# A change to a kernel

A Trainium2 kernel in raw Bass. Each change is traced through the code before it is run; then its result is given, and at the end why.

## The inputs

From the reference program:

~~~python
kernel_name = 'mk_xattn_ffn_d1_seqx_r8_da9ce2'
~~~

The reference program's inputs, by name, type and shape:

~~~text
x: float32 [16, 64, 128]
ctx_1024: float32 [16, 64, 128]
L0_xattn_igate_kernel: float32 [384, 8]
L0_xattn_igate_bias: float32 [8]
L0_xattn_fgate_kernel: float32 [384, 8]
L0_xattn_fgate_bias: float32 [8]
L0_xattn_outnorm_weight: float32 [8, 16]
L0_ffn_g1: float32 [128]
L0_ffn_be1: float32 [128]
L0_ffn_mix_w: float32 [128, 128]
L0_ffn_mix_b: float32 [128]
L0_ffn_g2: float32 [128]
L0_ffn_be2: float32 [128]
L0_ffn_router_w: float32 [128, 8]
L0_ffn_w1: float32 [8, 128, 512]
L0_ffn_b1: float32 [8, 512]
L0_ffn_w2: float32 [8, 512, 128]
L0_ffn_b2: float32 [8, 128]
~~~

## The kernel

This version passes the check below. Parts that the changes do not touch are left out, as marked.

~~~python
from contextlib import ExitStack
import concourse.bass as bass
from concourse import mybir
ALU = mybir.AluOpType
ACT = mybir.ActivationFunctionType
AX = mybir.AxisListType
F32 = mybir.dt.float32
F32R = mybir.dt.float32r
BF16 = mybir.dt.bfloat16
B, S, E, NH = 16, 64, 128, 8
DH = E // NH
NT = B * S // 128
NX, F = 8, 512
FC = F // 128
# ... lines 15 to 20 stand in the diff
        self.engine, self.sem, self.n = engine, sem, 0
    def mark(self, instruction):
        instruction.then_inc(self.sem, 1)
        self.n += 1
    def wait(self):
        self.engine.wait_ge(self.sem, self.n)
    def then(self, instruction):
        self.mark(instruction)
        self.wait()
def build(nc, x, ctx_in, ig_k, ig_b, fg_k, fg_b, onorm_w, g1, be1, mix_w, mix_b, g2, be2,
          router_w, w1, b1, w2, b2, out):
    stack = ExitStack()
    with stack:
        def sb(name, shape, dt=F32):
            return stack.enter_context(nc.sbuf_tensor(name, shape, dt))
        def sem(name):
            return stack.enter_context(nc.semaphore(name))
        ident = sb("ident", [128, 128])
# ... lines 39 to 45 left out
        head_of_row = sb("head_of_row", [128, NH, 16])
        h8 = sb("h8", [128, NH])
# ... lines 48 to 54 stand in the diff
        x1 = comb_all[:, 0].rearrange("p (j e) -> p j e", e=E)
        cx = comb_all[:, 1].rearrange("p (j e) -> p j e", e=E)
        qn = comb_all[:, 2].rearrange("p (j e) -> p j e", e=E)
        q_t = comb_all[:, 3].rearrange("p (j b t) -> p j b t", b=2, t=S)
        k_m = comb_all[:, 4:6].rearrange("p a (j g b t) -> p (a j) g b t", g=2, b=2, t=S)
# ... lines 60 to 62 left out
        wq = sb("wq", [128, 2, 16])
        wc = sb("wc", [128, 2, 16])
        gbias = sb("gbias", [128, 16])
        onw = sb("onw", [128, E])
        vecs = sb("vecs", [36, 128])
        vecs_t = sb("vecs_t", [128, 36])
        mixw = sb("mixw", [128, E])
        mixb = sb("mixb", [1, E])
        rw = sb("rw", [128, NX])
        b2s = sb("b2s", [NX, E])
# ... lines 73 to 79 stand in the diff
        lnf = sb("lnf", [128, NT, NH])
        logf = sb("logf", [128, NT, NH])
        a_tok = sb("a_tok", [128, NT * NH])
        a_hi = sb("a_hi", [128, NT * NH], F32R)
# ... lines 84 to 90 left out
        topx_hi = sb("topx_hi", [128, NH, S], F32R)
        topx_lo = sb("topx_lo", [128, NH, S], F32R)
# ... lines 93 to 129 stand in the diff
        n2 = sb("n2", [128, TOK])
        n2_hi = sb("n2_hi", [128, TOK], F32R)
# ... lines 132 to 137 left out
        part = uc[:].rearrange("p a n -> p (a n)")
        acc = usq[:].rearrange("p a n -> p (a n)")
        base_b = nrow
        fin = y0
# ... lines 142 to 146 left out
        comb_dram = nc.dram_tensor("comb_dram", (NX, TOK), F32, kind="Internal").ap()
# ... lines 148 to 166 stand in the diff
        x1v = x1.rearrange("p j (g e) -> p j g e", g=2)
        cxv = cx.rearrange("p j (g e) -> p j g e", g=2)
        x2v = x.rearrange("(jp t) s e -> jp s t e", jp=2)
        outv = out.rearrange("(jp t) s e -> jp s t e", jp=2)
        def load_raw(eng, e, slot):
            if isinstance(e, int):
                a, b = w1[e], w2[e]
            else:
                a, b = w1[bass.ds(e, 1), :, :].squeeze(0), w2[bass.ds(e, 1), :, :].squeeze(0)
            eng.dma_start(raw[:, slot, 0:F], a).then_inc(ld_raw[slot], 16)
            eng.dma_start(raw[:, slot, F:2 * F].rearrange("p (c d) -> p c d", c=FC),
                          b.rearrange("(c p) d -> p c d", p=128)).then_inc(ld_raw[slot], 16)
        @blk.sync
        def _(sp):
# ... lines 181 to 186 stand in the diff
                                 kern.rearrange("(c g r) h -> r c g h", c=3, g=2)).then_inc(s["ld_gate"], 16)
            for n, bias in ((0, fg_b), (1, ig_b)):
                sp.dma_start(gbias[:, 8 * n:8 * n + 8],
# ... lines 190 to 202 stand in the diff
            sp.wait_ge(s["comb_out"], 16)
            for half in range(2):
                sp.dma_start(comb_all[:, 4 * half:4 * half + 4, :],
                             comb_dram[4 * half:4 * half + 4, :].rearrange("(a e) t -> a e t", a=1)
                             .to_broadcast([128, 4, TOK])).then_inc(s["comb_in"], 16)
            with sp.Fori(1, NX // 2) as i:
                for slot in range(2):
# ... lines 210 to 219 stand in the diff
            k.then(pool.memset(ident[:], 0.0))
            pool.affine_select(out=ident[:], in_=ident[:], compare_op=ALU.not_equal, fill=1.0, base=0,
                               pattern=[[-1, 128]], channel_multiplier=1).then_inc(s["c_ident"], 1)
# ... lines 223 to 227 left out
            pool.tensor_tensor(eye2[:], ident[:, 0:S], ident[:, S:128], ALU.add).then_inc(s["c_small"], 1)
# ... lines 229 to 232 left out
            k.then(pool.affine_select(out=e8[:], in_=e8[:], compare_op=ALU.is_ge, fill=0.0, base=0,
                                      pattern=[[-DH, NH]], channel_multiplier=1))
            k.then(pool.affine_select(out=e8[:], in_=e8[:], compare_op=ALU.is_ge, fill=0.0, base=DH - 1,
# ... lines 236 to 246 stand in the diff
            for b in range(2):
# ... lines 248 to 252 left out
            k.then(pool.affine_select(out=v, in_=v, compare_op=ALU.is_ge, fill=0.0, base=0,
# ... lines 254 to 279 stand in the diff
                                   ).then_inc(s["p_wlo"], 1)
            w_low(0, 0)
            w_low(1, 1)
            with pool.Fori(1, NX // 2) as i:
                for slot in range(2):
# ... lines 285 to 299 stand in the diff
            pv = ps[:, 2:4, :].rearrange("p a (j b t) -> p a j b t", j=4, b=2)
            for rh in range(2):
                for b in range(2):
# ... lines 303 to 308 stand in the diff
                               ACT.Copy).then_inc(s["a_q"], 1)
            act.wait_ge(s["c_v2zero"], 2)
# ... lines 311 to 330 left out
            def decay(j):
                act.wait_ge(s["t_l"], j + 1)
# ... lines 333 to 358 stand in the diff
                n, expert = 8 * i + g, 2 * i + g // FC
                first = isinstance(i, int)
                act.wait_ge(s["t_up"], n + 1)
                src = ps[:, 2 * (g % 2):2 * (g % 2) + 2, :].rearrange("p a n -> p (a n)")
                bias = b1_now[:, g // FC % 2, g % FC:g % FC + 1]
# ... lines 364 to 381 left out
                    hidden(i, g)
# ... lines 383 to 389 stand in the diff
            m.then_inc(s["v_small"], 1)
            dve.memset(ones_row[:], 1.0).then_inc(s["v_small"], 1)
# ... lines 392 to 395 left out
            for j in range(NT):
                dve.wait_ge(s["v_stats"], j + 1)
# ... lines 398 to 405 stand in the diff
            dve.wait_ge(s["ld_gate"], 96)
            dve.tensor_tensor(wc[:], wg[:, 1], wg[:, 2], ALU.add).then_inc(s["v_wc"], 1)
# ... lines 408 to 410 left out
            dve.memset(v2[:], 0.0).then_inc(s["c_v2zero"], 1)
            dve.wait_ge(s["c_v2zero"], 1)
# ... lines 413 to 418 stand in the diff
                j = ORDER[n]
                dve.wait_ge(s["a_q"], j // 4 + 1)
                dve.wait_ge(s["c_small"], 3)
                if n >= 4:
                    dve.wait_ge(s["t_qk"], n - 3)
                for rh in range(2):
                    rows = slice(64 * rh, 64 * rh + 64)
# ... lines 426 to 438 stand in the diff
            dve.wait_ge(s["t_cs"], 1)
# ... lines 440 to 447 left out
                dve.tensor_copy(a_hi[rows, :], a_blk[rows, b]).then_inc(s["v_ahl"], 1)
# ... lines 449 to 465 left out
            dve.tensor_tensor(m_full[:], ps[:, 7, 0:64], top_a[:], ALU.add).then_inc(s["v_m"], 1)
            def weigh(j):
                dve.wait_ge(s["t_qk"], j + 1)
                dve.wait_ge(s["a_dec"], j + 1)
                if j >= 2:
                    dve.wait_ge(s["t_pv"], j - 1)
                dve.tensor_tensor(cmat[:, j % 2].rearrange("p h s -> p (h s)"), ps[:, 2 + j % 2, :],
                                  dec[:, j % 2, :], ALU.mult).then_inc(s["v_c"], 1)
            def w_high(e, slot):
                dve.tensor_scalar(b1_now[:, slot, :], vecs_t[:, bass.ds(FC * e, FC)], 1.0, None, ALU.mult
                                  ).then_inc(s["v_b1"], 1)
                dve.wait_ge(ld_raw[slot], e_loaded(e, slot))
# ... lines 478 to 514 stand in the diff
                dve.wait_ge(s["ld_onw"], 16)
                k.then(dve.tensor_tensor(attw[:, h4], att[:, h4], onw[:, None, :].to_broadcast([128, 4, E]),
# ... lines 517 to 565 stand in the diff
            dve.tensor_reduce(rsm[:, 0], logits, axis=AX.X, op=ALU.max).then_inc(s["v_rt"], 1)
# ... lines 567 to 585 left out
            def h_low(g_base, g):
                n = g_base + g
                dve.wait_ge(s["a_hi"], n + 1)
                if not (isinstance(g_base, int) and n < 4):
# ... lines 590 to 601 stand in the diff
            h_low(0, 1)
            dve.memset(acc, 0.0).then_inc(s["v_comb_e"], 1)
            dve.wait_ge(s["t_b2"], NT)
            dve.tensor_tensor(base_b[:].rearrange("p t e -> p (t e)"), ps[:, 4:6, :].rearrange("p a n -> p (a n)"),
                              base[:].rearrange("p t e -> p (t e)"), ALU.add).then_inc(s["v_base"], 1)
# ... lines 607 to 633 stand in the diff
                dve.tensor_tensor(fin[:, h4], ps[:, half, :].rearrange("p (t e) -> p t e", e=E), base_b[:, h4],
                                  ALU.add).then_inc(s["v_fin"], 1)
        @blk.tensor
        def _(pe):
            pe.wait_ge(s["c_ident"], 1)
            pe.wait_ge(s["ld_ctx"], 48)
# ... lines 640 to 663 stand in the diff
                if n >= 2:
                    pe.wait_ge(s["v_c"], n - 1)
# ... lines 666 to 682 left out
            def values(n):
                j = ORDER[n]
# ... lines 685 to 691 stand in the diff
            pe.wait_ge(s["v_logf"], 1)
            pe.wait_ge(s["c_small"], 3)
# ... lines 694 to 699 stand in the diff
            pe.wait_ge(s["a_cblk"], 2)
            pe.wait_ge(s["a_vecs"], 1)
# ... lines 702 to 704 left out
            pe.wait_ge(s["v_topx"], 2)
            pe.wait_ge(s["v_ahl"], 4)
# ... lines 707 to 712 stand in the diff
            for jp in range(2):
                pe.matmul(ps[64 * jp:64 * jp + 64, 6, 128:192], m_full[:], iv[:, jp], start=True, stop=True
                          ).then_inc(s["t_em"], 1)
            log_decay(1)
            for j in range(NT):
# ... lines 718 to 720 left out
                if j + 2 < NT:
                    scores(j + 2)
# ... lines 723 to 747 stand in the diff
# ... lines 748 to 768 left out
            def down(g_base, g):
# ... lines 770 to 775 left out
                for half in range(2):
                    o = ps[:, bank + half, :]
                    cols = slice(512 * half, 512 * half + 512)
# ... lines 779 to 785 stand in the diff
# ... lines 786 to 812 left out
            with pe.Fori(1, NX // 2 - 1) as expert_pair:
                for g in range(8):
# ... lines 815 to 822 stand in the diff
# ... lines 823 to 839 left out
~~~

## The check

Each version is built for the chip and then run in the instruction-level simulator with its race detector on. The run must end, and the outputs must be finite and agree with the reference within bounds. A version can fail by a data race, a semaphore race, a deadlock, NaN or inf, wrong values, a read of memory that it has not written, or a refusal by the build. The simulator fills memory that was never written with NaN and refuses most reads of bytes that still belong to an earlier tile.

## Change 1, to the kernel above

~~~diff
--- before.py
+++ after.py
@@ -15,6 +15,8 @@
 TOK = B * S
 NEG = -1.0e30
 LOWEST = -3.0e38
+UW = DH + 2
+T_BANK, Z_BANK = (4, 0), (5, 2)
 ORDER = [jp * (NT // 2) + jh for jh in range(NT // 2) for jp in range(2)]
 class Steps:
     def __init__(self, engine, sem):
@@ -48,7 +50,6 @@
         e8 = sb("e8", [128, NH])
         e4 = sb("e4", [128, NH // 2])
         zeros = sb("zeros", [128, S])
-        minus_half = sb("minus_half", [128, 32])
         rank = sb("rank", [128, NX])
         ones_row = sb("ones_row", [1, 128])
         comb_all = sb("comb_all", [128, NX, TOK])
@@ -73,7 +74,8 @@
         stats = sb("stats", [128, NT, 6])
         mv = sb("mv", [128, NT, 2])
         rstd = sb("rstd", [128, NT])
-        v2 = sb("v2", [128, NT, NH, 2, DH + 1])
+        vsum = sb("vsum", [128, NT, NH])
+        v2 = sb("v2", [128, NT, NH, 2, UW])
         gates = sb("gates", [128, NT, 16])
         absf = sb("absf", [128, NT, NH])
         ef = sb("ef", [128, NT, NH])
@@ -93,37 +95,36 @@
         em = sb("em", [128, 4, 2, NH])
         dec = sb("dec", [128, 2, NH * S])
         cmat = sb("cmat", [128, 2, NH, S])
+        rs_in = sb("rs_in", [128, 7, 32])
+        rs_ln = sb("rs_ln", [128, 7, 32])
+        rs_0 = sb("rs_0", [128, 7, 32])
+        rs_h = sb("rs_h", [128, 7, 32])
+        rs_t = sb("rs_t", [128, 7, 32])
+        rs_q = sb("rs_q", [128, 7, 32])
         t1 = sb("t1", [128, 2, 32])
         nrm = sb("nrm", [128, 2, 32])
         rn = sb("rn", [128, 2, 32])
-        s16 = sb("s16", [128, 2, 32])
-        mu = sb("mu", [128, 2, 32])
         uc = sb("uc", [128, 2, 4 * E])
         usq = sb("usq", [128, 2, 4 * E])
         v16 = sb("v16", [128, 2, 32])
         rn2 = sb("rn2", [128, 2, 32])
         hv = sb("hv", [128, 2, 32])
-        hve = sb("hve", [128, 2, 32])
-        hr = sb("hr", [128, 2, 32])
         hf = sb("hf", [128, 2, 32])
+        hmean = sb("hmean", [128, 2, 32])
         h_f = sb("h_f", [128, 2, TOK])
         att = h_f[:, 0].rearrange("p (t e) -> p t e", e=E)
         attw = h_f[:, 1].rearrange("p (t e) -> p t e", e=E)
         x_mid = sb("x_mid", [128, NT, E])
         st1 = sb("st1", [128, NT, 6])
         mv1 = sb("mv1", [128, NT, 2])
-        ve1 = sb("ve1", [128, NT])
-        r1 = sb("r1", [128, NT])
-        r1sq = sb("r1sq", [128, NT])
-        vn = sb("vn", [128, NT])
-        r1b = sb("r1b", [128, NT])
+        r1 = sb("r1", [128, 2, 2, 4])
+        mr1 = sb("mr1", [128, 2, 4])
         y0 = sb("y0", [128, NT, E])
         nrow = sb("nrow", [128, NT, E])
         n_t = sb("n_t", [128, TOK])
         z = sb("z", [128, NT, E])
         st2 = sb("st2", [128, NT, 6])
         mv2 = sb("mv2", [128, NT, 2])
-        ve2 = sb("ve2", [128, NT])
         r2 = sb("r2", [128, NT])
         zn = sb("zn", [128, NT, E])
         base = sb("base", [128, NT, E])
@@ -148,19 +149,19 @@
         ps = stack.enter_context(nc.psum_tensor("ps", [128, 8, 512], F32))
         names = (
             "ld_x ld_ctx ld_gate ld_x2 ld_onw ld_vecs ld_mix ld_rw ld_raw0 ld_raw1 comb_out comb_in "
-            "out_done c_pool c_ident c_identr c_pick c_masks c_v2zero c_small c_blkzero c_kzero "
+            "out_done c_pool c_newt c_ident c_identr c_pick c_masks c_v2zero c_small c_blkzero c_kzero "
             "p_rstd p_head p_ln1 p_ln2 v_wq "
-            "v_stats v_q v_logf v_chain v_gates v_absf v_a v_ahl v_scan v_topx v_m v_qd v_c v_small v_h8 v_wc "
+            "v_stats v_rs v_vsum v_newton v_mr1 v_q v_logf v_chain v_gates v_absf v_a v_ahl v_scan v_topx v_m v_qd v_c v_small v_h8 v_wc "
             "v_rn v_uc v_v16 v_mv1 v_nrow v_mv2 v_zn v_n2lo v_rt v_comb v_lo v_comb_e v_whi v_b1 p_wlo v_base v_fin "
-            "a_k a_q a_v2 a_exp a_ln a_cblk a_em a_dec a_usq a_nt a_n2 a_rexp a_combt a_h a_hi a_vecs a_id "
+            "a_k a_q a_v2 a_exp a_ln a_cblk a_em a_dec a_usq a_rs a_y0 a_nt a_n2 a_rexp a_combt a_h a_hi a_vecs a_id "
             "t_ctx t_q t_gates t_cs t_at t_ct t_em t_vecs t_l t_qk t_pv t_nrow t_z t_n2 t_router t_combt t_b2 "
             "t_up t_down t_fin"
         ).split()
         s = {n: sem(n) for n in names}
         ld_raw = [s["ld_raw0"], s["ld_raw1"]]
         def u_half(half):
-            v = ps[:, 4 + 2 * half:6 + 2 * half, 0:2 * NH * (DH + 1)]
-            return v.rearrange("p j (c d) -> p j c d", d=DH + 1)
+            v = ps[:, 4 + 2 * half:6 + 2 * half, 0:2 * NH * UW]
+            return v.rearrange("p j (c d) -> p j c d", d=UW)
         blk = (stack.enter_context(nc.Block()))
         xv = x.rearrange("(j b) s (g e) -> b s j g e", b=2, g=2)
         cv = ctx_in.rearrange("(j b) s (g e) -> b s j g e", b=2, g=2)
@@ -181,6 +182,9 @@
             sp.dma_start(x1v[0:64], xv[0]).then_inc(s["ld_x"], 16)
             for g in range(2):
                 sp.dma_start(x1v[64:128, :, 1 - g], xv[1, :, :, g]).then_inc(s["ld_x"], 16)
+            sp.dma_start(cxv[0:64], cv[0]).then_inc(s["ld_ctx"], 16)
+            for g in range(2):
+                sp.dma_start(cxv[64:128, :, 1 - g], cv[1, :, :, g]).then_inc(s["ld_ctx"], 16)
             for half in range(2):
                 for n, kern in ((0, fg_k), (1, ig_k)):
                     sp.dma_start(wg[64 * half:64 * half + 64, :, :, 8 * n:8 * n + 8],
@@ -190,13 +194,16 @@
                              bias.rearrange("(a h) -> a h", a=1).to_broadcast([128, NH])).then_inc(s["ld_gate"], 16)
             for jp in range(2):
                 sp.dma_start(x2[64 * jp:64 * jp + 64], x2v[jp]).then_inc(s["ld_x2"], 16)
+            load_raw(sp, 0, 0)
+            sp.dma_start(vecs[0:32, :], b1.rearrange("e (c f) -> (e c) f", f=128)).then_inc(s["ld_vecs"], 16)
+            for n, v in enumerate((g1, be1, g2, be2)):
+                sp.dma_start(vecs[32 + n:33 + n, :], v.rearrange("(a n) -> a n", a=1)).then_inc(s["ld_vecs"], 16)
             sp.dma_start(onw[:], onorm_w.rearrange("h d -> (h d)").rearrange("(a n) -> a n", a=1)
                          .to_broadcast([128, E])).then_inc(s["ld_onw"], 16)
             sp.dma_start(mixw[:], mix_w).then_inc(s["ld_mix"], 16)
             sp.dma_start(mixb[:], mix_b.rearrange("(a n) -> a n", a=1)).then_inc(s["ld_mix"], 16)
             sp.dma_start(rw[:], router_w).then_inc(s["ld_rw"], 16)
             sp.dma_start(b2s[:], b2).then_inc(s["ld_rw"], 16)
-            load_raw(sp, 0, 0)
             load_raw(sp, 1, 1)
             sp.wait_ge(s["a_combt"], 2)
             sp.dma_start(comb_dram, comb_t[:]).then_inc(s["comb_out"], 16)
@@ -210,10 +217,12 @@
                     sp.wait_ge(s["v_whi"], 2 * i + slot - 1)
                     sp.wait_ge(s["p_wlo"], 2 * i + slot - 1)
                     load_raw(sp, 2 * i + slot, slot)
-            sp.wait_ge(s["v_fin"], 2)
-            for jp in range(2):
-                sp.dma_start(outv[jp], fin[64 * jp:64 * jp + 64]).then_inc(s["out_done"], 16)
-            sp.wait_ge(s["out_done"], 32)
+            for half in range(2):
+                h4 = slice(4 * half, 4 * half + 4)
+                sp.wait_ge(s["v_fin"], half + 1)
+                for jp in range(2):
+                    sp.dma_start(outv[jp, :, h4], fin[64 * jp:64 * jp + 64, h4]).then_inc(s["out_done"], 16)
+            sp.wait_ge(s["out_done"], 64)
         @blk.gpsimd
         def _(pool):
             k = Steps(pool, s["c_pool"])
@@ -236,11 +245,6 @@
                                       pattern=[[DH, NH]], channel_multiplier=-1))
             k.then(pool.tensor_scalar(e8[:], e8[:], DH ** -0.5, None, ALU.mult))
             pool.tensor_tensor(e4[:], e8[:, 0:4], e8[:, 4:8], ALU.add).then_inc(s["c_small"], 1)
-            pool.wait_ge(s["v_stats"], 2 * NT)
-            pool.wait_ge(s["v_small"], 4)
-            k.then(pool.tensor_scalar(rstd[:], mv[:, :, 1], 1e-5, None, ALU.add))
-            pool.tensor_tensor(rstd[:], rstd[:], minus_half[:, 0:NT], ALU.pow).then_inc(s["p_rstd"], 1)
-            pool.wait_ge(s["p_rstd"], 1)
             pool.affine_select(out=head_of_row[:], in_=head_of_row[:], compare_op=ALU.is_equal, fill=0.0, base=0,
                                pattern=[[-1, NH], [-NH, 16]], channel_multiplier=1).then_inc(s["c_masks"], 1)
             pool.wait_ge(s["c_masks"], 1)
@@ -254,26 +258,6 @@
                                       pattern=[[-NH, NT], [-64, 2], [0, S]], channel_multiplier=1))
             pool.affine_select(out=v, in_=v, compare_op=ALU.is_ge, fill=0.0, base=NH - 1,
                                pattern=[[NH, NT], [64, 2], [0, S]], channel_multiplier=-1).then_inc(s["c_pick"], 1)
-            for half in range(2):
-                pool.wait_ge(s["v_rn"], half + 1)
-                k.then(pool.tensor_tensor(rn2[:, half], rn[:, half], rn[:, half], ALU.mult))
-                pool.wait_ge(s["v_v16"], half + 1)
-                k.then(pool.tensor_tensor(hv[:, half], v16[:, half], rn2[:, half], ALU.mult))
-                k.then(pool.tensor_scalar(hve[:, half], hv[:, half], 1.0 / DH, 1e-6, ALU.mult, ALU.add))
-                k.then(pool.tensor_tensor(hr[:, half], hve[:, half], minus_half[:], ALU.pow))
-                pool.tensor_tensor(hf[:, half], hr[:, half], rn[:, half], ALU.mult).then_inc(s["p_head"], 1)
-                h4 = slice(4 * half, 4 * half + 4)
-                pool.wait_ge(s["v_mv1"], 8 * (half + 1))
-                k.then(pool.tensor_scalar(ve1[:, h4], mv1[:, h4, 1], 1e-5, None, ALU.add))
-                pool.tensor_tensor(r1[:, h4], ve1[:, h4], minus_half[:, 0:4], ALU.pow).then_inc(s["p_ln1"], 1)
-                pool.wait_ge(s["p_ln1"], 2 * half + 1)
-                k.then(pool.tensor_tensor(r1sq[:, h4], r1[:, h4], r1[:, h4], ALU.mult))
-                k.then(pool.tensor_tensor(vn[:, h4], mv1[:, h4, 1], r1sq[:, h4], ALU.mult))
-                k.then(pool.tensor_scalar(vn[:, h4], vn[:, h4], 1e-5, None, ALU.add))
-                pool.tensor_tensor(r1b[:, h4], vn[:, h4], minus_half[:, 0:4], ALU.pow).then_inc(s["p_ln1"], 1)
-                pool.wait_ge(s["v_mv2"], 8 * (half + 1))
-                k.then(pool.tensor_scalar(ve2[:, h4], mv2[:, h4, 1], 1e-5, None, ALU.add))
-                pool.tensor_tensor(r2[:, h4], ve2[:, h4], minus_half[:, 0:4], ALU.pow).then_inc(s["p_ln2"], 1)
             def w_low(e, slot):
                 pool.wait_ge(s["v_whi"], e + 1)
                 pool.tensor_tensor(w_lo[:, slot, :], raw[:, slot, :], w_hi[:, slot, :].bitcast(F32), ALU.subtract
@@ -285,15 +269,15 @@
                     w_low(2 * i + slot, slot)
         @blk.scalar
         def _(act):
-            act.dma_start(cxv[0:64], cv[0]).then_inc(s["ld_ctx"], 16)
-            for g in range(2):
-                act.dma_start(cxv[64:128, :, 1 - g], cv[1, :, :, g]).then_inc(s["ld_ctx"], 16)
-            act.dma_start(vecs[0:32, :], b1.rearrange("e (c f) -> (e c) f", f=128)).then_inc(s["ld_vecs"], 16)
-            for n, v in enumerate((g1, be1, g2, be2)):
-                act.dma_start(vecs[32 + n:33 + n, :], v.rearrange("(a n) -> a n", a=1)).then_inc(s["ld_vecs"], 16)
+            act.preload_act_table_set("natural_log_exp_and_others")
             act.wait_ge(s["c_ident"], 1)
             act.activation(ident_r[:], ident[:], ACT.Copy).then_inc(s["a_id"], 1)
             act.activation(ident_bf[:], ident[:], ACT.Copy).then_inc(s["a_id"], 1)
+            def rsqrt_guess(u, k, n):
+                act.wait_ge(s["v_rs"], k)
+                act.activation(rs_ln[:, u, 0:n], rs_in[:, u, 0:n], ACT.Ln).then_inc(s["a_rs"], 1)
+                act.wait_ge(s["a_rs"], 2 * k - 1)
+                act.activation(rs_0[:, u, 0:n], rs_ln[:, u, 0:n], ACT.Exp, scale=-0.5).then_inc(s["a_rs"], 1)
             act.wait_ge(s["t_ctx"], NT)
             act.wait_ge(s["c_kzero"], 1)
             kv = k_m.rearrange("p (a j) g b t -> p a j g b t", a=2)
@@ -303,6 +287,7 @@
                     for a in range(2):
                         act.activation(kv[64 * rh:64 * rh + 64, a, :, rh ^ b, b, :],
                                        pv[64 * rh:64 * rh + 64, a, :, b, :], ACT.Copy).then_inc(s["a_k"], 1)
+            rsqrt_guess(0, 1, NT)
             for a in range(2):
                 act.wait_ge(s["t_q"], 4 * (a + 1))
                 act.activation(q_t[:, 4 * a:4 * a + 4].rearrange("p j b t -> p (j b t)"), ps[:, a, :],
@@ -333,26 +318,43 @@
                 if j >= 2:
                     act.wait_ge(s["v_c"], j - 1)
                 act.activation(dec[:, j % 2, :], ps[:, j % 2, :], ACT.Exp).then_inc(s["a_dec"], 1)
-            for j in range(NT):
-                decay(j)
-                if j == 0:
+            def centred_squares(half):
+                act.wait_ge(s["v_uc"], half + 1)
+                act.activation(usq[:, half, :], uc[:, half, :], ACT.Square).then_inc(s["a_usq"], 1)
+            def first_norm(half):
+                act.wait_ge(s["v_mr1"], half + 1)
+                for i in range(4):
+                    act.activation(y0[:, 4 * half + i], x_mid[:, 4 * half + i], ACT.Identity,
+                                   bias=mr1[:, half, i:i + 1], scale=r1[:, half, 0, i:i + 1]).then_inc(s["a_y0"], 1)
+            def affine_t(half, out, col, sem_t, sem_a):
+                act.wait_ge(sem_t, 4 * (half + 1))
+                act.activation(out[:, 512 * half:512 * half + 512], ps[:, T_BANK[half], :], ACT.Identity,
+                               bias=vecs_t[:, col + 1:col + 2], scale=vecs_t[:, col:col + 1]).then_inc(sem_a, 1)
+            for n in range(NT):
+                decay(n)
+                if n == 0:
                     act.wait_ge(s["t_em"], 2)
                     act.activation(em[:].rearrange("p jh b h -> p b jh h"),
                                    ps[:, 6, 128:192].rearrange("p (b jh h) -> p b jh h", b=2, h=NH),
                                    ACT.Exp, scale=-1.0).then_inc(s["a_em"], 1)
-            for half in range(2):
-                act.wait_ge(s["v_uc"], half + 1)
-                act.activation(usq[:, half, :], uc[:, half, :], ACT.Square).then_inc(s["a_usq"], 1)
-                cols = slice(512 * half, 512 * half + 512)
-                act.wait_ge(s["t_nrow"], 4 * (half + 1))
-                act.wait_ge(s["a_vecs"], 1)
-                act.activation(n_t[:, cols], ps[:, half, :], ACT.Identity, bias=vecs_t[:, 33:34],
-                               scale=vecs_t[:, 32:33]).then_inc(s["a_nt"], 1)
-                act.wait_ge(s["t_n2"], 4 * (half + 1))
-                act.activation(n2[:, cols], ps[:, half, :], ACT.Identity, bias=vecs_t[:, 35:36],
-                               scale=vecs_t[:, 34:35]).then_inc(s["a_n2"], 1)
-                act.activation(n2_hi[:, cols], ps[:, half, :], ACT.Identity, bias=vecs_t[:, 35:36],
-                               scale=vecs_t[:, 34:35]).then_inc(s["a_n2"], 1)
+                if n == 5:
+                    centred_squares(0)
+                if n == 6:
+                    rsqrt_guess(1, 2, 32)
+            rsqrt_guess(3, 3, 8)
+            first_norm(0)
+            centred_squares(1)
+            affine_t(0, n_t, 32, s["t_nrow"], s["a_nt"])
+            rsqrt_guess(2, 4, 32)
+            rsqrt_guess(5, 5, 4)
+            rsqrt_guess(4, 6, 8)
+            first_norm(1)
+            affine_t(0, n2, 34, s["t_n2"], s["a_n2"])
+            affine_t(0, n2_hi, 34, s["t_n2"], s["a_n2"])
+            affine_t(1, n_t, 32, s["t_nrow"], s["a_nt"])
+            rsqrt_guess(6, 7, 4)
+            affine_t(1, n2, 34, s["t_n2"], s["a_n2"])
+            affine_t(1, n2_hi, 34, s["t_n2"], s["a_n2"])
             act.wait_ge(s["v_rt"], 2)
             act.activation(rt[:, 1], rt[:, 0], ACT.Exp).then_inc(s["a_rexp"], 1)
             def hidden(i, g):
@@ -383,7 +385,6 @@
         @blk.vector
         def _(dve):
             k = Steps(dve, s["v_chain"])
-            dve.memset(minus_half[:], -0.5).then_inc(s["v_small"], 1)
             dve.memset(zeros[:], 0.0).then_inc(s["v_small"], 1)
             for e in range(NX):
                 m = dve.memset(rank[:, e:e + 1], float(NX - e))
@@ -398,8 +399,25 @@
                 dve.bn_aggr(mv[:, j], stats[:, j]).then_inc(s["v_stats"], 1)
             dve.memset(a_blk[:], 0.0).then_inc(s["c_blkzero"], 1)
             dve.memset(c_blk[:], 0.0).then_inc(s["c_blkzero"], 1)
+            def rsqrt_begin(u, n, mark=True):
+                k.mark(dve.tensor_scalar(rs_h[:, u, 0:n], rs_in[:, u, 0:n], -0.5, None, ALU.mult))
+            def rsqrt_end(u, n, guess, dst, times=None):
+                dve.wait_ge(s["a_rs"], 2 * guess)
+                r0 = rs_0[:, u, 0:n]
+                k.mark(dve.tensor_tensor(rs_t[:, u, 0:n], r0, r0, ALU.mult))
+                if times is not None:
+                    k.mark(dve.tensor_tensor(rs_q[:, u, 0:n], r0, times, ALU.mult))
+                    r0 = rs_q[:, u, 0:n]
+                k.wait()
+                k.then(dve.tensor_tensor(rs_h[:, u, 0:n], rs_t[:, u, 0:n], rs_h[:, u, 0:n], ALU.mult))
+                dve.scalar_tensor_tensor(out=dst, in0=rs_h[:, u, 0:n], scalar=1.5, in1=r0, op0=ALU.add,
+                                         op1=ALU.mult).then_inc(s["v_newton"], 1)
             dve.wait_ge(s["v_stats"], 2 * NT)
-            dve.wait_ge(s["p_rstd"], 1)
+            dve.tensor_scalar(rs_in[:, 0, 0:NT], mv[:, :, 1], 1e-5, None, ALU.add).then_inc(s["v_rs"], 1)
+            dve.wait_ge(s["v_rs"], 1)
+            rsqrt_begin(0, NT)
+            rsqrt_end(0, NT, 1, rstd[:])
+            dve.wait_ge(s["v_newton"], 1)
             for j in range(NT):
                 dve.tensor_scalar(qn[:, j], x1[:, j], mv[:, j, 0:1], rstd[:, j:j + 1], ALU.subtract, ALU.mult
                                   ).then_inc(s["v_q"], 1)
@@ -413,6 +431,15 @@
             for b in range(2):
                 m = dve.memset(v2[64 * b:64 * b + 64, :, :, b, DH:DH + 1], 1.0)
             m.then_inc(s["c_v2zero"], 1)
+            dve.wait_ge(s["ld_ctx"], 48)
+            dve.tensor_reduce(vsum[:].rearrange("p j h -> p (j h)"), cx.rearrange("p j (h d) -> p (j h) d", d=DH),
+                              axis=AX.X, op=ALU.add).then_inc(s["v_vsum"], 1)
+            dve.wait_ge(s["v_vsum"], 1)
+            dve.tensor_scalar(v2[0:64, :, :, 0, DH + 1], vsum[0:64], 1.0 / DH, None, ALU.mult
+                              ).then_inc(s["v_vsum"], 1)
+            for g in range(2):
+                dve.tensor_scalar(v2[64:128, :, 4 * g:4 * g + 4, 1, DH + 1], vsum[64:128, :, 4 - 4 * g:8 - 4 * g],
+                                  1.0 / DH, None, ALU.mult).then_inc(s["v_vsum"], 1)
             dve.wait_ge(s["c_masks"], 3)
             dve.tensor_reduce(h8[:], head_of_row[:], axis=AX.X, op=ALU.add).then_inc(s["v_h8"], 1)
             def q_diag(n):
@@ -426,13 +453,14 @@
                     for g in range(2):
                         dve.tensor_tensor(qd[rows, n % 4, g], q_t[rows, j, rh ^ g, None, :].to_broadcast([64, 4, S]),
                                           e4[rows, :, None].to_broadcast([64, 4, S]), ALU.mult).then_inc(s["v_qd"], 1)
+            q_diag(0)
+            q_diag(1)
             dve.wait_ge(s["t_gates"], NT)
             dve.tensor_tensor(gates[:], ps[:, 4, 0:128].rearrange("p (j g) -> p j g", g=16),
                               gbias[:, None, :].to_broadcast([128, NT, 16]), ALU.add).then_inc(s["v_gates"], 1)
             dve.wait_ge(s["v_gates"], 1)
             dve.scalar_tensor_tensor(out=absf[:], in0=gates[:, :, 0:8], scalar=-1.0, in1=gates[:, :, 0:8],
                                      op0=ALU.mult, op1=ALU.max).then_inc(s["v_absf"], 1)
-            q_diag(0)
             dve.wait_ge(s["a_ln"], 1)
             dve.scalar_tensor_tensor(out=logf[:], in0=gates[:, :, 0:8], scalar=0.0, in1=lnf[:], op0=ALU.min,
                                      op1=ALU.subtract).then_inc(s["v_logf"], 1)
@@ -478,37 +506,39 @@
                 dve.tensor_scalar(w_hi[:, slot, :], raw[:, slot, :], 1.0, None, ALU.mult).then_inc(s["v_whi"], 1)
             def e_loaded(e, slot):
                 return (e - slot) * 16 + 32
-            q_diag(1)
-            for j in range(NT):
-                weigh(j)
-                if j + 2 < NT:
-                    q_diag(j + 2)
-            dve.wait_ge(s["a_vecs"], 1)
-            w_high(0, 0)
-            w_high(1, 1)
-            def heads(half):
+            def heads_centre(half):
                 u = u_half(half)
                 sums = u[:, :, :, DH]
                 v = lambda t: t[:, half].rearrange("p (j c) -> p j c", j=2)
                 dve.wait_ge(s["t_pv"], 4 * (half + 1))
                 dve.wait_ge(s["a_em"], 1)
                 emv = em[:, 2 * half:2 * half + 2].rearrange("p j b h -> p j (b h)")
+                k.mark(dve.tensor_copy(v(hmean), u[:, :, :, DH + 1]))
                 k.then(dve.scalar_tensor_tensor(out=v(t1), in0=sums, scalar=-1.0, in1=emv,
                                                 op0=ALU.mult, op1=ALU.max))
-                k.then(dve.tensor_tensor(v(nrm), sums, v(t1), ALU.max))
+                k.mark(dve.tensor_tensor(v(nrm), sums, v(t1), ALU.max))
+                ucv = uc[:, half].rearrange("p (j c d) -> p j c d", j=2, d=DH)
+                dve.tensor_tensor(ucv, u[:, :, :, 0:DH], v(hmean)[:, :, :, None].to_broadcast([128, 2, 16, DH]),
+                                  ALU.subtract).then_inc(s["v_uc"], 1)
+                k.wait()
                 k.then(dve.tensor_scalar(nrm[:, half], nrm[:, half], 1e-6, None, ALU.add))
-                dve.reciprocal(rn[:, half], nrm[:, half]).then_inc(s["v_rn"], 1)
-                k.then(dve.tensor_reduce(v(s16), u[:, :, :, 0:DH], axis=AX.X, op=ALU.add))
-                k.then(dve.tensor_scalar(mu[:, half], s16[:, half], 1.0 / DH, None, ALU.mult))
-                ucv = uc[:, half].rearrange("p (j c d) -> p j c d", j=2, d=DH)
-                dve.tensor_tensor(ucv, u[:, :, :, 0:DH], v(mu)[:, :, :, None].to_broadcast([128, 2, 16, DH]),
-                                  ALU.subtract).then_inc(s["v_uc"], 1)
+                k.then(dve.reciprocal(rn[:, half], nrm[:, half]))
+                k.mark(dve.tensor_tensor(rn2[:, half], rn[:, half], rn[:, half], ALU.mult))
+            def heads_norm(half, guess):
+                u = 1 + half
                 dve.wait_ge(s["v_uc"], half + 1)
                 dve.wait_ge(s["a_usq"], half + 1)
-                dve.tensor_reduce(v16[:, half], usq[:, half].rearrange("p (c d) -> p c d", d=DH), axis=AX.X,
-                                  op=ALU.add).then_inc(s["v_v16"], 1)
+                k.then(dve.tensor_reduce(v16[:, half], usq[:, half].rearrange("p (c d) -> p c d", d=DH), axis=AX.X,
+                                         op=ALU.add))
+                k.then(dve.tensor_tensor(hv[:, half], v16[:, half], rn2[:, half], ALU.mult))
+                dve.tensor_scalar(rs_in[:, u, :], hv[:, half], 1.0 / DH, 1e-6, ALU.mult, ALU.add
+                                  ).then_inc(s["v_rs"], 1)
+                dve.wait_ge(s["v_rs"], guess)
+                rsqrt_begin(u, 32)
+            def heads_out(half, guess):
                 h4 = slice(4 * half, 4 * half + 4)
-                dve.wait_ge(s["p_head"], half + 1)
+                rsqrt_end(1 + half, 32, guess, hf[:, half], rn[:, half])
+                dve.wait_ge(s["v_newton"], guess)
                 k.then(dve.tensor_tensor(att[:, h4].rearrange("p t (h d) -> p (t h) d", d=DH),
                                          uc[:, half].rearrange("p (c d) -> p c d", d=DH),
                                          hf[:, half, :, None].to_broadcast([128, 32, DH]), ALU.mult))
@@ -517,49 +547,87 @@
                                          ALU.mult))
                 dve.wait_ge(s["ld_x2"], 32)
                 k.then(dve.tensor_tensor(x_mid[:, h4], attw[:, h4], x2[:, h4], ALU.add))
+            def tile_stats(half, st, out, src, sem_v):
                 for t in range(4 * half, 4 * half + 4):
-                    dve.bn_stats(st1[:, t], x_mid[:, t]).then_inc(s["v_mv1"], 1)
+                    dve.bn_stats(st[:, t], src[:, t]).then_inc(sem_v, 1)
                 for i, t in enumerate(range(4 * half, 4 * half + 4)):
-                    dve.wait_ge(s["v_mv1"], 8 * half + i + 1)
-                    dve.bn_aggr(mv1[:, t], st1[:, t]).then_inc(s["v_mv1"], 1)
-            def norms(half):
-                dve.wait_ge(s["v_mv1"], 8 * (half + 1))
-                dve.wait_ge(s["p_ln1"], 2 * half + 1)
-                tiles = range(4 * half, 4 * half + 4)
-                for t in tiles:
-                    k.mark(dve.tensor_scalar(y0[:, t], x_mid[:, t], mv1[:, t, 0:1], r1[:, t:t + 1],
-                                             ALU.subtract, ALU.mult))
+                    dve.wait_ge(sem_v, 8 * half + i + 1)
+                    dve.bn_aggr(out[:, t], st[:, t]).then_inc(sem_v, 1)
+                dve.wait_ge(sem_v, 8 * half + 8)
+            def norms_stats(half, guess):
+                h4, u = slice(4 * half, 4 * half + 4), 3 + half
+                tile_stats(half, st1, mv1, x_mid, s["v_mv1"])
+                k.mark(dve.tensor_scalar(rs_in[:, u, 0:4], mv1[:, h4, 1], 1e-5, None, ALU.add))
                 k.wait()
-                dve.wait_ge(s["p_ln1"], 2 * half + 2)
-                for t in tiles:
-                    dve.tensor_scalar(nrow[:, t], y0[:, t], r1b[:, t:t + 1], None, ALU.mult
-                                      ).then_inc(s["v_nrow"], 1)
-            def mixed(half):
+                dve.tensor_scalar(rs_in[:, u, 4:8], mv1[:, h4, 1], 1.0 + 1e-5, 1e-10, ALU.mult, ALU.add
+                                  ).then_inc(s["v_rs"], 1)
+                dve.wait_ge(s["v_rs"], guess)
+                rsqrt_begin(u, 8)
+            def norms_out(half, guess):
+                rsqrt_end(3 + half, 8, guess, r1[:, half].rearrange("p a t -> p (a t)"))
+                dve.wait_ge(s["v_newton"], guess)
+                for i in range(4):
+                    t = 4 * half + i
+                    dve.tensor_scalar(nrow[:, t], x_mid[:, t], mv1[:, t, 0:1], r1[:, half, 1, i:i + 1],
+                                      ALU.subtract, ALU.mult).then_inc(s["v_nrow"], 1)
+                dve.scalar_tensor_tensor(out=mr1[:, half], in0=mv1[:, 4 * half:4 * half + 4, 0], scalar=-1.0,
+                                         in1=r1[:, half, 0], op0=ALU.mult, op1=ALU.mult).then_inc(s["v_mr1"], 1)
+            def mixed_stats(half, guess):
+                h4, u = slice(4 * half, 4 * half + 4), 5 + half
+                dve.wait_ge(s["t_z"], 4 * (half + 1))
+                dve.wait_ge(s["a_y0"], 4 * (half + 1))
+                k.then(dve.tensor_tensor(z[:, h4], ps[:, Z_BANK[half], :].rearrange("p (t e) -> p t e", e=E),
+                                         y0[:, h4], ALU.add))
+                tile_stats(half, st2, mv2, z, s["v_mv2"])
+                dve.tensor_scalar(rs_in[:, u, 0:4], mv2[:, h4, 1], 1e-5, None, ALU.add).then_inc(s["v_rs"], 1)
+                dve.wait_ge(s["v_rs"], guess)
+                rsqrt_begin(u, 4)
+            def mixed_out(half, guess):
                 h4 = slice(4 * half, 4 * half + 4)
-                dve.wait_ge(s["t_z"], 4 * (half + 1))
-                k.then(dve.tensor_tensor(z[:, h4], ps[:, 2 + half, :].rearrange("p (t e) -> p t e", e=E), y0[:, h4],
-                                         ALU.add))
-                for t in range(4 * half, 4 * half + 4):
-                    dve.bn_stats(st2[:, t], z[:, t]).then_inc(s["v_mv2"], 1)
-                for i, t in enumerate(range(4 * half, 4 * half + 4)):
-                    dve.wait_ge(s["v_mv2"], 8 * half + i + 1)
-                    dve.bn_aggr(mv2[:, t], st2[:, t]).then_inc(s["v_mv2"], 1)
-                k.mark(dve.tensor_tensor(base[:, h4], z[:, h4], x_mid[:, h4], ALU.add))
-                dve.wait_ge(s["v_mv2"], 8 * (half + 1))
-                dve.wait_ge(s["p_ln2"], half + 1)
+                rsqrt_end(5 + half, 4, guess, r2[:, h4])
+                dve.wait_ge(s["v_newton"], guess)
                 for t in range(4 * half, 4 * half + 4):
                     dve.tensor_scalar(zn[:, t], z[:, t], mv2[:, t, 0:1], r2[:, t:t + 1],
                                       ALU.subtract, ALU.mult).then_inc(s["v_zn"], 1)
+                k.mark(dve.tensor_tensor(base[:, h4], z[:, h4], x_mid[:, h4], ALU.add))
             def low_n2(half):
                 cols = slice(512 * half, 512 * half + 512)
                 dve.wait_ge(s["a_n2"], 2 * (half + 1))
                 dve.tensor_tensor(n2_lo[:, cols], n2[:, cols], n2_hi[:, cols].bitcast(F32), ALU.subtract
                                   ).then_inc(s["v_n2lo"], 1)
-            for half in range(2):
-                heads(half)
-                norms(half)
-                mixed(half)
-                low_n2(half)
+            q_diag(2)
+            weigh(0)
+            q_diag(3)
+            weigh(1)
+            q_diag(4)
+            weigh(2)
+            q_diag(5)
+            weigh(3)
+            q_diag(6)
+            weigh(4)
+            q_diag(7)
+            heads_centre(0)
+            weigh(5)
+            heads_norm(0, 2)
+            weigh(6)
+            heads_out(0, 2)
+            weigh(7)
+            norms_stats(0, 3)
+            norms_out(0, 3)
+            heads_centre(1)
+            heads_norm(1, 4)
+            mixed_stats(0, 5)
+            heads_out(1, 4)
+            norms_stats(1, 6)
+            mixed_out(0, 5)
+            norms_out(1, 6)
+            low_n2(0)
+            dve.wait_ge(s["a_vecs"], 1)
+            w_high(0, 0)
+            mixed_stats(1, 7)
+            mixed_out(1, 7)
+            low_n2(1)
+            w_high(1, 1)
             logits = ps[:, 6, 0:64].rearrange("p (t e) -> p t e", e=NX)
             wide = lambda n: rsm[:, n, :, None].to_broadcast([128, NT, NX])
             dve.wait_ge(s["t_router"], NT)
@@ -590,12 +658,13 @@
                     dve.wait_ge(s["t_down"], n - 3)
                 dve.tensor_tensor(h_lo[:, g % 4, :], h_f[:, g % 2, :], h_hi[:, g % 4, :].bitcast(F32),
                                   ALU.subtract).then_inc(s["v_lo"], 1)
-            def combine(e, slot):
+            def weigh_y(e, slot, halves=slice(0, 2)):
                 bank = 6 - 2 * slot
                 dve.wait_ge(s["t_down"], 4 * e + 4)
                 dve.wait_ge(s["v_comb_e"], 2 * e + 1)
                 dve.tensor_tensor(part, ps[:, bank:bank + 2, :].rearrange("p a n -> p (a n)"),
                                   comb_all[:, bass.ds(e, 1), :].squeeze(1), ALU.mult).then_inc(s["v_comb_e"], 1)
+            def add_y(e):
                 dve.wait_ge(s["v_comb_e"], 2 * e + 2)
                 dve.tensor_tensor(acc, part, acc, ALU.add).then_inc(s["v_comb_e"], 1)
             h_low(0, 0)
@@ -607,27 +676,42 @@
             for g in range(2, 5):
                 h_low(0, g)
             dve.wait_ge(s["comb_in"], 32)
-            combine(0, 0)
+            weigh_y(0, 0)
+            h_low(0, 5)
+            add_y(0)
             w_high(2, 0)
-            for g in range(5, 8):
-                h_low(0, g)
+            h_low(0, 6)
+            h_low(0, 7)
             with dve.Fori(1, NX // 2 - 1) as i:
                 for u in range(2):
                     h_low(8 * i, 4 * u)
-                    combine(2 * i + u - 1, 1 - u)
+                    weigh_y(2 * i + u - 1, 1 - u)
+                    h_low(8 * i, 4 * u + 1)
+                    add_y(2 * i + u - 1)
                     w_high(2 * i + u + 1, 1 - u)
-                    for g in range(1, 4):
-                        h_low(8 * i, 4 * u + g)
+                    h_low(8 * i, 4 * u + 2)
+                    h_low(8 * i, 4 * u + 3)
             last = NX - 2
             h_low(4 * last, 0)
-            combine(last - 1, 1)
+            weigh_y(last - 1, 1)
+            h_low(4 * last, 1)
+            add_y(last - 1)
             w_high(last + 1, 1)
-            for g in range(1, 5):
+            for g in range(2, 5):
                 h_low(4 * last, g)
-            combine(last, 0)
-            for g in range(5, 8):
-                h_low(4 * last, g)
-            combine(last + 1, 1)
+            weigh_y(last, 0)
+            h_low(4 * last, 5)
+            add_y(last)
+            h_low(4 * last, 6)
+            h_low(4 * last, 7)
+            dve.wait_ge(s["v_comb_e"], 2 * NX - 1)
+            for half in range(2):
+                cols = slice(512 * half, 512 * half + 512)
+                dve.wait_ge(s["t_down"], 4 * NX - 1 + half)
+                dve.tensor_tensor(part[:, cols], ps[:, 4 + half, :], comb_all[:, NX - 1, cols], ALU.mult
+                                  ).then_inc(s["v_comb_e"], 1)
+                dve.wait_ge(s["v_comb_e"], 2 * NX + 2 * half)
+                dve.tensor_tensor(acc[:, cols], part[:, cols], acc[:, cols], ALU.add).then_inc(s["v_comb_e"], 1)
             for half in range(2):
                 dve.wait_ge(s["t_fin"], 4 * (half + 1))
                 h4 = slice(4 * half, 4 * half + 4)
@@ -640,24 +724,25 @@
             for j in range(NT):
                 pe.transpose(ps[:, 2 + j // 4, 128 * (j % 4):128 * (j % 4) + 128], cx[:, j], ident[:]
                              ).then_inc(s["t_ctx"], 1)
+            def gate_cols(j):
+                return ps[:, 4, 16 * j:16 * j + 16]
+            pe.wait_ge(s["a_k"], 8)
+            pe.wait_ge(s["v_wc"], 1)
+            for j in range(NT):
+                for g in range(2):
+                    pe.matmul(gate_cols(j), k_m[:, j, g].rearrange("p b t -> p (b t)"), wc[:, g],
+                              start=(j + g == 0), stop=True, skip_group_check=True)
             for j in range(NT):
                 pe.wait_ge(s["v_q"], j + 1)
                 pe.transpose(ps[:, j // 4, 128 * (j % 4):128 * (j % 4) + 128], qn[:, j], ident[:]
                              ).then_inc(s["t_q"], 1)
-            pe.wait_ge(s["a_k"], 8)
-            pe.wait_ge(s["v_wc"], 1)
             pe.wait_ge(s["v_wq"], 3)
             for j in range(NT):
                 pe.wait_ge(s["a_q"], j // 4 + 1)
-                o = ps[:, 4, 16 * j:16 * j + 16]
-                for g in range(2):
-                    pe.matmul(o, k_m[:, j, g].rearrange("p b t -> p (b t)"), wc[:, g], start=(g == 0), stop=(g == 1))
                 for b in range(2):
-                    m = pe.matmul(o[64 * b:64 * b + 64], q_t[:, j, b], wq[:, b], start=False, stop=True,
+                    m = pe.matmul(gate_cols(j)[64 * b:64 * b + 64], q_t[:, j, b], wq[:, b], start=False, stop=True,
                                   skip_group_check=True)
                 m.then_inc(s["t_gates"], 1)
-            pe.wait_ge(s["ld_vecs"], 80)
-            pe.transpose(ps[:, 7, 256:292], vecs[:], ident[0:36, 0:36]).then_inc(s["t_vecs"], 1)
             def scores(n):
                 j = ORDER[n]
                 pe.wait_ge(s["v_qd"], 4 * (n + 1))
@@ -685,7 +770,7 @@
                 jp, jh = j // 4, j % 4
                 pe.wait_ge(s["v_c"], n + 1)
                 for h in range(NH):
-                    o = ps[64 * jp:64 * jp + 64, 4 + jh, 0:2 * NH * (DH + 1)].rearrange(
+                    o = ps[64 * jp:64 * jp + 64, 4 + jh, 0:2 * NH * UW].rearrange(
                         "p (b h d) -> p b h d", b=2, h=NH)[:, :, h, :]
                     m = pe.matmul(o, cmat[:, n % 2, h], v2[:, j, h], start=True, stop=True)
                 m.then_inc(s["t_pv"], 1)
@@ -694,6 +779,8 @@
             pe.matmul(ps[:, 5, 0:64], tri[:], logf[:].rearrange("p j h -> p (j h)"), start=True, stop=True
                       ).then_inc(s["t_cs"], 1)
             scores(0)
+            pe.wait_ge(s["ld_vecs"], 80)
+            pe.transpose(ps[:, 7, 256:292], vecs[:], ident[0:36, 0:36]).then_inc(s["t_vecs"], 1)
             pe.wait_ge(s["v_a"], 2)
             pe.matmul(ps[:, 6, 0:64], a_blk[:].rearrange("p b c -> p (b c)"), eye2[:], start=True, stop=True
                       ).then_inc(s["t_at"], 1)
@@ -707,6 +794,7 @@
             pe.wait_ge(s["a_id"], 3)
             pe.wait_ge(s["c_masks"], 3)
             pe.wait_ge(s["a_v2"], 3)
+            pe.wait_ge(s["v_vsum"], 4)
             log_decay(0)
             pe.wait_ge(s["v_m"], 1)
             iv = ident[:].rearrange("p (b jp jh h) -> p jp b jh h", b=2, jh=4, jp=2)
@@ -723,25 +811,28 @@
                     log_decay(j + 2)
             def token_tile(t):
                 return slice(128 * (t % 4), 128 * (t % 4) + 128)
-            for half in range(2):
-                tiles = range(4 * half, 4 * half + 4)
-                if half == 0:
-                    pe.wait_ge(s["a_dec"], NT)
-                for t in tiles:
-                    pe.wait_ge(s["v_nrow"], t + 1)
-                    pe.transpose(ps[:, half, token_tile(t)], nrow[:, t], ident[:]).then_inc(s["t_nrow"], 1)
+            def transpose_tiles(half, src, sem_v, sem_t):
+                for t in range(4 * half, 4 * half + 4):
+                    pe.wait_ge(sem_v, t + 1)
+                    pe.transpose(ps[:, T_BANK[half], token_tile(t)], src[:, t], ident[:]).then_inc(sem_t, 1)
+            def mix(half):
                 pe.wait_ge(s["a_nt"], half + 1)
-                pe.wait_ge(s["ld_mix"], 32)
-                pe.wait_ge(s["v_c"], NT)
-                for t in tiles:
-                    o = ps[:, 2 + half, token_tile(t)]
+                for t in range(4 * half, 4 * half + 4):
+                    o = ps[:, Z_BANK[half], token_tile(t)]
                     nt_tile = n_t[:, 128 * t:128 * t + 128]
                     pe.matmul(o, nt_tile, mixw[:], start=True, stop=False)
                     pe.matmul(o, nt_tile, ident[:], start=False, stop=False)
                     pe.matmul(o, ones_row[:], mixb[:], start=False, stop=True).then_inc(s["t_z"], 1)
-                for t in tiles:
-                    pe.wait_ge(s["v_zn"], t + 1)
-                    pe.transpose(ps[:, half, token_tile(t)], zn[:, t], ident[:]).then_inc(s["t_n2"], 1)
+            pe.wait_ge(s["v_uc"], 1)
+            pe.wait_ge(s["ld_mix"], 32)
+            transpose_tiles(0, nrow, s["v_nrow"], s["t_nrow"])
+            mix(0)
+            pe.wait_ge(s["a_dec"], NT)
+            pe.wait_ge(s["v_c"], NT)
+            transpose_tiles(0, zn, s["v_zn"], s["t_n2"])
+            transpose_tiles(1, nrow, s["v_nrow"], s["t_nrow"])
+            mix(1)
+            transpose_tiles(1, zn, s["v_zn"], s["t_n2"])
             pe.wait_ge(s["ld_rw"], 32)
             pe.wait_ge(s["a_n2"], 4)
             pe.wait_ge(s["v_uc"], 2)
@@ -779,7 +870,8 @@
                     pe.matmul(o, hi, h_hi[:, g % 4, cols], start=(c == 0), stop=False)
                     pe.matmul(o, lo, h_hi[:, g % 4, cols], start=False, stop=False)
                     m = pe.matmul(o, hi, h_lo[:, g % 4, cols], start=False, stop=(c == FC - 1))
-                m.then_inc(s["t_down"], 1)
+                    if half or (isinstance(n, int) and n == NX * FC - 1):
+                        m.then_inc(s["t_down"], 1)
             pe.wait_ge(s["v_n2lo"], 2)
             up(0, 0)
             up(0, 1)
@@ -815,8 +907,8 @@
                     turn(8 * expert_pair, g)
             for g in range(8):
                 turn(NX * FC - 8, g)
-            pe.wait_ge(s["v_comb_e"], 2 * NX + 1)
             for t in range(NT):
+                pe.wait_ge(s["v_comb_e"], 2 * NX + 1 + 2 * (t // 4))
                 pe.transpose(ps[:, t // 4, token_tile(t)], acc[:, 128 * t:128 * t + 128], ident[:]
                              ).then_inc(s["t_fin"], 1)
 INPUTS = ["x", "ctx_1024", "L0_xattn_igate_kernel", "L0_xattn_igate_bias", "L0_xattn_fgate_kernel",
~~~

### Trace

1. Hunks, in order.
- Constants: UW = 18, `T_BANK, Z_BANK = (4, 0), (5, 2)`; `minus_half` removed; `vsum`, the `rs_*` tiles, `hmean`, `mr1` and a new `r1` shape added.
- Semaphores v_rs, v_vsum, v_newton, v_mr1, a_rs, a_y0 added.
- sync: ctx and vecs loads moved here from scalar, `load_raw(sp, 0, 0)` moved earlier; output in two halves, out_done 64.
- gpsimd: all pow work removed.
- scalar: Ln/Exp guesses, `first_norm`, `affine_t`, new order.
- vector: rsqrt refinement, mean column DH+1 in v2, heads/norms/mixed interleaved, `combine` split, last expert done by halves.
- tensor: gate matmuls moved, vecs transpose moved, banks 4/5/0/2 for the norms, t_down incremented inside the half loop, fin waits split.

2. Do the rsqrt indices match on both engines? The vector engine raises v_rs for u = 0, 1, 3, 2, 5, 4, 6 with guesses 1 to 7. ACT runs `rsqrt_guess` (0,1), (1,2), (3,3), (2,4), (5,5), (4,6), (6,7). Each guess makes two a_rs increments, so `dve.wait_ge(s["a_rs"], 2 * guess)` meets the right one. The `rsqrt_end` calls run 1, 2, 3, 4, 5, 6, 7, so each v_newton wait fits. In `rsqrt_end`, rs_t, rs_q and rs_h are covered by `k.wait()`.

3. Arithmetic. rs_h = -0.5x, multiplied by r squared, plus 1.5, times r: one Newton step. The second norm formerly took rsqrt(var/(var+eps)+eps) times r1. The product is rsqrt(var(1+eps)+eps²), and the code has `1.0 + 1e-5, 1e-10`. y0 is x·r1 − mean·r1 through mr1. These agree.

4. Could the ACT/vector interleave stall? `centred_squares(0)` at n = 5 needs v_uc 1, from `heads_centre(0)` after weigh(4) and q_diag(7). It needs t_pv 4, reached from weigh(3). q_diag(7) needs t_qk 4. weigh(5) then needs a_dec 6, already issued at n = 5. weigh(6) needs decay(6), which follows centred_squares(0). weigh(7) needs decay(7), after guess 2, and v_rs 2 comes from `heads_norm(0, 2)` before weigh(6). `centred_squares(1)` follows first_norm(0), whose v_mr1 comes just before heads_centre(1). No cycle in the printed lines.

5. PSUM width: 2·8·18 = 288 columns of 512. Bank 7 columns 256:292 hold the transposed vecs, overlapped by the values; PE has `pe.wait_ge(s["a_vecs"], 1)` before that. Where ACT waits for t_vecs is left out, so whether the moved transpose can block it is not visible.

6. Does v2's new column get written before use? The memset of v2 is ordered by `c_v2zero`. Three writes take v_vsum to 4, and PE has `pe.wait_ge(s["v_vsum"], 4)`. For the upper partitions, heads 4g read vsum at 4−4g, the swap made by `1 - g` in the load. Rows of the other b stay zero. The mean column is sound.

7. Gates: the first matmul has start at j+g = 0 only. The Trainium skill's PSUM page says that the flag clears the whole bank's bits and later matmuls overwrite where they are clear. Each j has its own columns; g = 0 overwrites, g = 1 and the q parts add. The q transposes go to banks 0 and 1, so bank 4 keeps its bits. v_wc needs no PE result in the printed lines, so moving its wait earlier makes no visible cycle.

8. Norm banks. Bank 4 (nrow, half 0) and bank 5 (z) are written after v_uc 1, the last vector read of u_half(0). Values for n = 4..7 go to banks 6 and 7. zn overwrites bank 4 only after v_zn, which follows t_z, which follows a_nt 1. Banks 0 and 2 follow `a_dec` NT and `v_c` NT. The bank changes hold.

9. Removed waits. v_small now totals 3 (zeros, rank, ones_row); the visible wait for 4 went with the gpsimd block, and any other is in omitted lines. The explicit ACT wait on a_vecs is gone, but PE waits for it before the matmuls that raise t_em, and ACT waits `t_em` 2.

10. v_comb_e: the acc memset gives 1; experts 0..6 add two each, giving 15 = 2·NX − 1. The tail gives 16, 17, 18, 19, with waits 16 and 18 on vector and 17 and 19 on PE. All right.

11. t_down. `if half or (isinstance(n, int) and n == NX * FC - 1):` gives one increment per group for n = 0..30, at half 1. For n = 31 there are two. Count: after n = 0, 1; after n = 3, 4, which is what `weigh_y(0)` awaits with 4e+4; a middle one, n = 15, 16 for e = 3; after n = 30, 31. Then n = 31 half 0 gives 32, and half 1 gives 33. `h_low`'s `t_down, n - 3` agrees with one per group.

12. Is the tail's wait on that scale? It is `dve.wait_ge(s["t_down"], 4 * NX - 1 + half)`, so 31 for half 0 and 32 for half 1. Value 31 is reached when group 30 finishes, before group 31's first half. Value 32 is reached when half 0 of group 31 finishes, before half 1. The old combine(7, 1) waited for 32 at one per group, so for group 31 itself. Both new waits are one short.

13. Does something else order these? The vector engine runs h_low for n = 31, whose v_lo lets PE start group 31's last product. It then waits v_comb_e 15, already due from expert 6, and t_down 31. Neither depends on group 31's matmuls. The read is `ps[:, 4 + half, :]`; expert 7 is slot 1, so bank = 6 − 2 = 4, the same bank that `o = ps[:, bank + half, :]` accumulates into for n = 31, as `weigh_y`'s own mapping fixes. No later wait comes before the multiply. PE's fin transposes come after v_comb_e 17 and cannot help.

14. So the vector engine reads bank 4 while PE may be accumulating group 31 there, then bank 5 likewise. The PSUM page warns that TensorE and VectorE on one bank and quadrant at once collide, and that an error rather than a stall results. The partial sum would also lack the last chunk.

15. Remaining: output halves wait v_fin 1 and 2, four DMAs make 64. Fine.

16. Ranking: the missing order between group 31's matmuls and the tail's reads exists on every schedule, whatever the timing. Wrong values would be its consequence, but the race detector should report the unordered accesses first. The omitted ACT and v_small lines carry a small deadlock risk. The forecast is a data race on PSUM banks 4 and 5.

Verdict before the run: it fails with a data race (chance of passing: 4 in 100).

### Result

The version failed with a data race.

~~~text
PsumBankConflict: PSUM bank conflict (core 0): PE WRITE(ps) and the earlier DVE READ(ps) both use PSUM bank 4, partitions 0-31, and nothing orders them: the earlier instruction is DVE instruction #306 and engine PE is only synchronized with DVE instructions through #305.
Prior Instruction I-1051 : DVE TensorTensor wait:S[t_down]>=31 out=[dt.float32@uc_set:[[1024, 128], [1, 512]]] in=[dt.float32@ps_set+2048:[[4096, 128], [1, 512]], dt.float32@comb_all_set+7168:[[8192, 128], [1, 512]]] op=AluOpType.mult  update:S[v_comb_e]++1
Current Instruction I-1773 :  PE Matmult wait:S[v_lo]>=32 out=[dt.float32@ps_set+2048:[[4096, 128], [1, 512]]] in=[dt.float32r@h_hi_set+3072:[[4096, 128], [1, 512]], dt.float32r@w_hi_set+1920:[[2048, 128], [1, 128]]] start_tensor_calc=False stop_tensor_calc=False tile_size=(128, 128) tile_position=(0, 0) 
~~~

## Trying a fix

Step 12 found it: DVE instruction #306 is the tail multiply on `t_down` >= 31, one short, and the PE write waiting on `v_lo` >= 32 is group 31's in bank 4. The repair must wait for 32, then 33 for bank 5.

~~~diff
--- before.py
+++ after.py
@@ -708,5 +708,5 @@
             for half in range(2):
                 cols = slice(512 * half, 512 * half + 512)
-                dve.wait_ge(s["t_down"], 4 * NX - 1 + half)
+                dve.wait_ge(s["t_down"], 4 * NX + half)
                 dve.tensor_tensor(part[:, cols], ps[:, 4 + half, :], comb_all[:, NX - 1, cols], ALU.mult
                                   ).then_inc(s["v_comb_e"], 1)
~~~

Groups 0 to 30 raise `t_down` to 31, and group 31 adds one after each half, so 32 orders the bank 4 read and 33 the bank 5 read. Both are reachable, because PE waits on nothing from the tail until its final transposes. If the left-out lines of `down` number groups differently, 33 would never come and DVE would deadlock. A wrong value that the race hid is the other, smaller risk. Chance of passing: 91 in 100.

The patched version passed the check.

The run confirms that the kernel ends without a race, with values in bounds; the patched version was not run on a chip. The patch cures the fault: each half is read after its own last matmul. Nothing of the change is given up, since the bank 4 read may still overlap PE's bank 5 matmuls. The forecast's "PE waits on nothing from the tail until its final transposes" rests partly on left-out lines; the run shows only that no deadlock occurs.

## Why change 1 failed

The rule is in the message: a PE write and a vector read of one PSUM bank and partitions need an order between them. Before the change, `combine(last + 1, 1)` waited for `4 * e + 4`, a count that group 31 completed only after both halves. The Trainium skill's PSUM page says that on a chip such an overlap raises `PSUM_COLLISION` and colliding reads return wrong data, so a chip would be exposed to harm.

The trace in hindsight. The forecast was right, and steps 11 to 14 decided it. The message confirms the bank 4 pair. The bank 5 pair of step 14 is not in the message, but follows from the same arithmetic, and the patch changes both waits. Steps 5 and 9 left doubts on left-out lines, about the wait for `t_vecs` and any other wait on `v_small`. The patched version passes with only the tail wait changed, so neither deadlocks in the simulator. Step 7 is wrong that `v_wc` needs no PE result: on the vector engine it comes after `rsqrt_end(0, NT, 1, rstd[:])`, whose wait on `a_rs` needs ACT's first guess, and ACT makes that guess only after its wait on `t_ctx`. PE raises `t_ctx` before it waits for `v_wc`, so the step's finding of no cycle there holds.

To carry over. When a change adds or moves a semaphore's increments or changes a wait's count, recount the value after each increment, and check that each wait's count is reached, and not before the data that the wait guards is complete.
